# A change to a kernel

A Trainium2 kernel in raw Bass. Each change is traced through the code before it is run; then its result is given, and at the end why.

## The inputs

The reference program's inputs, by name, type and shape:

~~~text
x: float32 [2, 512, 128]
ctx_1024: float32 [2, 77, 128]
mask_1x1xSxS2_ik0: int32 [1, 1, 512, 77]
mask_1x1xSxS2_fk1: float32 [1, 1, 512, 77]
mask_BxS2_bk0: bool [2, 77]
L0_ffn_w_gate: float32 [384, 128]
L0_ffn_w_up: float32 [384, 128]
L0_ffn_w_down: float32 [128, 384]
L1_xattn_Wq: float32 [128, 128]
L1_xattn_bq: float32 [128]
L1_xattn_Wk: float32 [128, 128]
L1_xattn_bk: float32 [128]
L1_xattn_Wv: float32 [128, 128]
L1_xattn_bv: float32 [128]
L1_xattn_Wo: float32 [128, 128]
L1_xattn_bo: float32 [128]
L1_ffn_ln1_weight: float32 [128]
L1_ffn_ln1_bias: float32 [128]
L1_ffn_ln2_weight: float32 [128]
L1_ffn_ln2_bias: float32 [128]
L1_ffn_qkv_weight: float32 [256, 128]
L1_ffn_proj_weight: float32 [128, 128]
L1_ffn_router_weight: float32 [128, 8]
L1_ffn_moe_w1: float32 [8, 128, 512]
L1_ffn_moe_w2: float32 [8, 512, 128]
L2_xattn_Wq: float32 [128, 128]
L2_xattn_bq: float32 [128]
L2_xattn_Wk: float32 [128, 128]
L2_xattn_bk: float32 [128]
L2_xattn_Wv: float32 [128, 128]
L2_xattn_bv: float32 [128]
L2_xattn_Wo: float32 [128, 128]
L2_xattn_bo: float32 [128]
L2_ffn_Wqkv: float32 [6, 128, 3072]
L2_ffn_q_scale: float32 [6, 64]
L2_ffn_k_scale: float32 [6, 64]
L2_ffn_Wo: float32 [6, 1024, 128]
L2_ffn_ln_g: float32 [6, 128]
L2_ffn_ln_b: float32 [6, 128]
L2_ffn_W1: float32 [6, 128, 682]
L2_ffn_b1: float32 [6, 682]
L2_ffn_W2: float32 [6, 341, 128]
L2_ffn_b2: float32 [6, 128]
L3_xattn_g1: float32 [128]
L3_xattn_b1: float32 [128]
L3_xattn_g2: float32 [128]
L3_xattn_b2: float32 [128]
L3_xattn_Wq: float32 [128, 1024]
L3_xattn_Wkv: float32 [128, 2048]
L3_xattn_Wout: float32 [1024, 128]
L3_ffn_gamma: float32 [128]
L3_ffn_beta: float32 [128]
L3_ffn_router_w: float32 [8, 128]
L3_ffn_W1: float32 [8, 128, 512]
L3_ffn_W2: float32 [8, 512, 128]
~~~

## The kernel

This version passes the check below. Parts that the changes do not touch are left out, as marked.

~~~python
from contextlib import ExitStack
import numpy as np
import concourse.bass as bass
from concourse import mybir
F32 = mybir.dt.float32
F16 = mybir.dt.float16
BF16 = mybir.dt.bfloat16
I32 = mybir.dt.int32
U8 = mybir.dt.uint8
ALU = mybir.AluOpType
ACT = mybir.ActivationFunctionType
X = mybir.AxisListType.X
PARTS = 8
P = 128
B = 2
S = 512
T = B * S
NT = T // P
KC = 77
H = 16
EPS = 1e-5
BIG = 1e30
NEG = -1e30
SEG = 8
SC = S // SEG
STEPS = KC + SEG - 1
ROWS = SEG + KC + SEG
RING = 12
COPY = 4
assert STEPS % RING == 0 and RING % COPY == 0
DH = P // H
# ... lines 32 to 39 left out
DEPTH = 6
D2 = 64
WIN = 32
INNER = H * D2
# ... lines 44 to 55 left out
def build(nc, io):
    ctx = ExitStack()
    n = Tally()
    def sem(name):
        return ctx.enter_context(nc.semaphore(name))
    def sb(name, shape, dt=F32, at=None):
        return (at or ctx).enter_context(nc.sbuf_tensor(name, shape, dt))
    def dram(name, shape, dt=F32):
        return nc.dram_tensor(name, shape, dt, kind="Internal").ap()
    def view(ap, offset, dims):
        return bass.AP(tensor=ap.tensor, offset=offset, ap=dims)
    PS = ctx.enter_context(nc.psum_tensor("PS", [P, 8, 512], F32))
    x = sb("x", [P, B, S])
    xn = sb("xn", [P, B, S])
    xc = sb("xc", [P, B, S])
    sq = sb("sq", [P, B, S])
# ... lines 72 to 77 left out
    def const(name):
        a, w = C_AT[name]
        return cst[:, a:a + w]
# ... lines 81 to 83 left out
    ident = const("ident")
    loaded = sem("loaded")
    x_ready = sem("x_ready")
# ... lines 87 to 94 left out
        def link(self, eng, ins):
            ins.then_inc(self.s, 1)
            eng.wait_ge(self.s, n(self.who, self.s))
    order = Chain(vec_step)
    class Norm:
# ... lines 100 to 110 left out
        def wait(self, eng, who, halves=2):
# ... lines 112 to 139 left out
        def act(self, act):
# ... lines 141 to 144 left out
            _, rows = self.rows(self.parts[0])
            act.wait_ge(self.var_ready, n("act", self.var_ready))
            act.activation(rstd[0:rows, 0, :], PS[0:rows, self.banks[self.parts[0]], 0:64], ACT.Sqrt,
                           bias=cst[0:rows, C_AT["eps"][0]:C_AT["eps"][0] + 1]).then_inc(self.std_ready, 1)
        def dve(self, dve, src, dst, gamma=None, beta=None):
# ... lines 150 to 155 left out
            _, rows = self.rows(self.parts[0])
# ... lines 157 to 169 left out
    class Align:
# ... lines 171 to 245 left out
        def act(self, act):
            act.wait_ge(loaded, 16 * LOADS)
            for b in range(B):
                act.activation(self.dist[:, b, 0:P], ctxN[:, b, :], ACT.Square,
                               accum_out=self.aa[:, b:b + 1]).then_inc(self.aa_ready, 1)
# ... lines 251 to 279 left out
        def dve(self, dve):
# ... lines 281 to 291 left out
            with dve.Fori(0, STEPS // RING) as i:
                for k in range(RING):
                    now, last = self.ring[:, k, :], self.ring[:, (k - 1) % RING, :]
# ... lines 295 to 321 left out
            with dve.Fori(0, (KC - 1) // 4) as i:
                for k in range(4):
                    at = dve.snap(i * -4 + (KC - 1 - k))
                    dve.wait_ge(self.walked, i * 4 + k + 1)
                    dve.scalar_tensor_tensor(
                        self.pick[:, k % 2, :], iota[0:B, :], self.ent[:, bass.ds(at, 1)],
                        self.path[:, bass.ds(at, 1), :].rearrange("p a b -> p (a b)"), ALU.is_equal, ALU.mult,
                        accum_out=self.ent[:, bass.ds(at - 1, 1)]).then_inc(self.walked, 1)
# ... lines 330 to 479 left out
    class ContextAttention:
        COUNTS = dict(w_in=64, mask_ready=1, pads=1, kv_prod=3, kv_ready=3, kb_ready=2, vb_prod=6, vb_ready=6, q_prod=2,
                      q_ready=2, scores=NT, scores_read=NT, centred=NT, exps=NT, rden_ready=NT, probs=NT,
                      turned=3 * NT, pT_ready=3 * NT, mixed=NT, o_ready=2, out_prod=2)
# ... lines 484 to 490 left out
            self.mraw = sb(name("mraw"), [P, NT // B, KC], I32 if mask_is_int else F32, at=at)
# ... lines 492 to 500 left out
            self.pT = sb(name("pT"), [P, 2, HKC, P], at=at)
            self.o = sb(name("o"), [P, B, S], at=at)
            self.mx = sb(name("mx"), [P, 2, H], at=at)
            self.den = sb(name("den"), [P, 2, H], at=at)
            self.rden = sb(name("rden"), [P, 2, H], at=at)
# ... lines 506 to 517 left out
        def pe_prepare(self, pe):
# ... lines 519 to 526 left out
            for b in range(B):
                for c in range(HKC):
                    bank, at = 3 * b + c // 4, P * (c % 4)
# ... lines 530 to 533 left out
        def act_prepare(self, act):
            act.wait_ge(self.kv_prod, self.past["kv_prod"] + 1)
            act.activation(self.k[:, :, :].rearrange("p b k -> p (b k)"), PS[:, 0, 0:B * KC], ACT.Identity,
                           bias=column(self.tag + "_bk")).then_inc(self.kv_ready, 1)
# ... lines 538 to 635 left out
        def dve(self, dve):
            scale = float(1.0 / np.sqrt(np.float32(DH)))
# ... lines 638 to 923 left out
    class Stack:
        TILES = S // P
# ... lines 926 to 982 left out
        def load_w(self, sp, l, k):
            src = io["st_wqkv"][bass.ds(l, 1), :, INNER * k:INNER * k + INNER].rearrange("a p n -> p (a n)")
            sp.dma_start(self.wqkv[:, k, :], src).then_inc((self.wq_in, self.wk_in, self.wv_in)[k], 16)
        def load_f(self, sp, l):
            one = lambda name: io[name][bass.ds(l, 1)]
# ... lines 988 to 995 left out
        def sp_shift(self, sp, u):
            for t in range(4):
# ... lines 998 to 1004 left out
                for e in range(2):
                    for h in range(2):
                        first, count = 4 * t + 1 - h, 4 - (t == 3 and h == 0)
                        rows = slice(64 * e + WIN * h, 64 * e + WIN * h + WIN)
                        src = view(self.v_out, t * P * INNER + 512 * e, [[INNER, WIN], [WIN * INNER, count], [1, 512]])
# ... lines 1010 to 1032 left out
        def pe_proj(self, pe, u, t, ms):
# ... lines 1034 to 1036 left out
            for m in ms:
# ... lines 1038 to 1048 left out
                k, half = ((2, 0), (2, 1), (0, 0), (0, 1), (1, 0), (1, 1))[m]
# ... lines 1050 to 1059 left out
        def pe_turn(self, pe, u, t, g, number):
            pe.wait_ge(self.r_ready, (4 * u + t) * 4 + g + 1)
            if not isinstance(number, int) or number > 0:
                pe.wait_ge(self.evac, number)
            for j in range(4):
                mm = pe.transpose(PS[:, 7, P * j:P * j + P], self.r[:, t % 2, g, P * j:P * j + P], ident)
            mm.then_inc(self.turned, 1)
        def act_turn(self, act, u, t, g, number):
            act.wait_ge(self.turned, number + 1)
            src = PS[:, 7, :].rearrange("p (c n) -> p c n", c=4)
            c = 4 * (g % 2)
            dst = self.qT[:, c:c + 4, P * t:P * t + P] if g < 2 else self.kT[:, c:c + 4, WIN + P * t:WIN + P * t + P]
# ... lines 1072 to 1086 left out
        def dve_proj(self, dve, u, t, cs):
            T = 4 * u + t
            for c in cs:
                m, k = c + 2, c // 2
                ps = PS[:, 4 + m % 3, :]
# ... lines 1092 to 1148 left out
        def pe_scores(self, pe, u, t, number, between=None):
            T = 4 * u + t
            pe.wait_ge(self.evac, number)
            pe.wait_ge(self.sub_done, T + 1)
            for e in range(2):
                pe.matmul(PS[:, e, :], self.identb[:, :],
                          self.wmask[:, min(t, 1), :].unsqueeze(1).broadcast_to([P, 8, 2 * WIN]),
                          start=True, stop=False, skip_group_check=True)
            for e in range(2):
                if e == 1 and between is not None:
                    between()
                for c in range(8):
                    for w in range(4):
                        q = P * t + WIN * w
                        mm = pe.matmul(PS[WIN * w:WIN * w + WIN, e, D2 * c:D2 * c + D2],
                                       self.qT[64 * e:64 * e + 64, c, q:q + WIN],
                                       self.kT[64 * e:64 * e + 64, c, q:q + 2 * WIN],
                                       start=False, stop=(c == 7), skip_group_check=True,
                                       tile_position=(64 * e, WIN * w))
            mm.then_inc(self.scores, 1)
# ... lines 1169 to 1176 left out
        def act_turn_p(self, act, u, t, half, number):
            act.wait_ge(self.turned, number + 1)
            if half == 0:
                act.wait_ge(self.pv_done, 4 * u + t + 4)
            act.activation(self.pT[:, 4 * half:4 * half + 4, :], PS[:, 7, :].rearrange("p (c n) -> p c n", c=4),
                           ACT.Copy).then_inc(self.evac, 1)
        def pe_mix(self, pe, u, t, number):
            T = 4 * u + t
            pe.wait_ge(self.evac, number)
            pe.wait_ge(self.vshift[t], (u + 1) * 64)
            pe.wait_ge(self.on_ready, T + 1)
            pe.sem_inc(self.mix_begun, 1)
            for e in range(2):
                rows = slice(64 * e, 64 * e + 64)
                for c in range(8):
                    for w in range(4):
                        g = slice(WIN * w, WIN * w + WIN)
                        mm = pe.matmul(PS[g, 2 + e, D2 * c:D2 * c + D2], self.pT[rows, c, g],
                                       self.vv[rows, 4 * t + w, D2 * c:D2 * c + D2], start=True, stop=True,
                                       tile_position=(64 * e, WIN * w), skip_group_check=True)
            mm.then_inc(self.pv_done, 1)
        def pe_turn_o(self, pe, u, t, half, number):
# ... lines 1199 to 1203 left out
            mm.then_inc(self.turned, 1)
        def act_turn_o(self, act, u, t, half, number):
            act.wait_ge(self.turned, number + 1)
            act.activation(self.oT[:, 4 * half:4 * half + 4, P * t:P * t + P],
                           PS[:, 7, :].rearrange("p (c n) -> p c n", c=4), ACT.Copy).then_inc(self.evac, 1)
        def act_exp(self, act, u, t):
            act.wait_ge(self.sub_done, 4 * u + t + 2)
            act.activation(self.e[:, :, :, :], self.e[:, :, :, :], ACT.Exp, scale=8.0).then_inc(self.exps, 1)
        def dve_max(self, dve, u, t, number):
            T = 4 * u + t
            heads = lambda a: a.rearrange("p (e c) -> p e c", e=2)
            dve.wait_ge(self.scores, T + 1)
            ps = PS[:, 0:2, :].rearrange("p e (c k) -> p e c k", c=8)
            dve.tensor_reduce(heads(self.mx[:, :]), ps, X, ALU.max).then_inc(self.mx_ready, 1)
            dve.wait_ge(self.mx_ready, T + 1)
            dve.wait_ge(self.turned, number)
            dve.wait_ge(self.den_ready, T + 1)
            dve.tensor_tensor(self.e[:, :, :, :].rearrange("p c e k -> p e c k"), ps,
                              heads(self.mx[:, :]).unsqueeze(3).broadcast_to([P, 2, 8, 2 * WIN]),
                              ALU.subtract).then_inc(self.sub_done, 1)
        def dve_sum(self, dve, u, t):
            T = 4 * u + t
            dve.wait_ge(self.exps, T + 1)
# ... lines 1227 to 1230 left out
            dve.reciprocal(self.rden[:, t % 2, :], self.den[:, :]).then_inc(self.rden_ready, 1)
        def dve_out(self, dve, u, t, number):
            T = 4 * u + t
            dve.wait_ge(self.pv_done, T + 1 + 4)
            dve.wait_ge(self.rden_ready, T + 1)
            dve.wait_ge(self.turned, number)
            dve.tensor_tensor(self.on[:, :, :, :].rearrange("p c e d -> p e c d"),
                              PS[:, 2:4, :].rearrange("p e (c d) -> p e c d", c=8),
                              self.rden[:, t % 2, :].rearrange("p (e c) -> p e c", e=2).unsqueeze(3)
                              .broadcast_to([P, 2, 8, D2]), ALU.mult).then_inc(self.on_ready, 1)
# ... lines 1241 to 1246 left out
        def pe_mean(self, pe, u):
            pe.wait_ge(self.xf_ready, u + 1)
            pe.matmul(PS[:, 3, :], const("mean"), self.xf[:, :], start=True, stop=True).then_inc(self.mean, 1)
# ... lines 1250 to 1261 left out
        def pe_ffn(self, pe, u):
            pe.wait_ge(self.ffn_in, u + 1)
            for j, (a, w) in enumerate(self.CHUNKS):
                bank = 2 * (j % 2)
# ... lines 1266 to 1277 left out
        def act_ln_square(self, act, u):
            act.wait_ge(self.centred, u + 1)
            act.activation(sq[:, 0, :], xc[:, 0, :], ACT.Square).then_inc(self.lnsq, 1)
        def act_ln_root(self, act, u):
            act.wait_ge(self.var, u + 1)
            a = C_AT["eps"][0]
            act.activation(rstd[0:8, 0, :], PS[0:8, 3, 0:64], ACT.Sqrt, bias=cst[0:8, a:a + 1]).then_inc(self.std, 1)
        def act_ffn(self, act, u):
            for j, (a, w) in enumerate(self.CHUNKS):
# ... lines 1287 to 1289 left out
                act.activation(self.gel[0:w, j % 2, :], PS[0:w, 2 * (j % 2) + 1, :], ACT.Gelu,
                               bias=self.sv[0:w, 6 + j:7 + j]).then_inc(self.gelu, 1)
        def shift(self, dve, b, dst, signal):
            dve.tensor_copy(dst[0:64, :], x[0:64, b, :])
            dve.tensor_copy(dst[64:P, 1:], x[64:P, b, 0:S - 1]).then_inc(signal, 1)
        def dve_wo(self, dve, u):
            b = self.b_of(u)
            dve.wait_ge(self.wo_done, u + 1)
            dve.tensor_tensor(x[:, b, :], x[:, b, :], PS[:, 2, :], ALU.add).then_inc(self.xu_ready, 1)
# ... lines 1299 to 1304 left out
        def dve_ln_root(self, dve, u):
            dve.wait_ge(self.std, u + 1)
            dve.reciprocal(rstd[0:8, 1, :], rstd[0:8, 0, :]).then_inc(self.rstd, 1)
# ... lines 1308 to 1314 left out
        def dve_ffn(self, dve, u):
            b = self.b_of(u)
            for j, (a, w) in enumerate(self.CHUNKS):
                dve.wait_ge(self.gelu, u * 3 + j + 1)
                dve.scalar_tensor_tensor(self.hid[0:w, j, :], PS[0:w, 2 * (j % 2), :], self.sv[0:w, 3 + j:4 + j],
                                         self.gel[0:w, j % 2, :], ALU.add, ALU.mult).then_inc(self.act_ready, 1)
# ... lines 1321 to 1422 left out
        def act_slot(self, act, slot, nxt):
            u = self.at(slot)
            g = lambda with_next, last=None: self.group(u, with_next if nxt or last is None else last)
            ahead = lambda t, *ms: self.act_ahead(act, slot, nxt, t, ms)
            turn_p = lambda t, half, number: self.act_turn_p(act, u, t, half, number)
            turn_o = lambda t, half, number: self.act_turn_o(act, u, t, half, number)
# ... lines 1429 to 1487 left out
        def dve_slot(self, dve, slot, nxt, tables=None):
            u = self.at(slot)
            g = lambda with_next, last=None: self.group(u, with_next if nxt or last is None else last)
            ahead = lambda t, *cs: self.dve_ahead(dve, slot, nxt, t, cs)
            self.dve_sum(dve, u, 0)
            self.dve_max(dve, u, 1, g(2))
            self.dve_out(dve, u, 0, g(0))
# ... lines 1495 to 1499 left out
            self.dve_max(dve, u, 2, g(8))
            self.dve_out(dve, u, 1, g(10))
            self.dve_sum(dve, u, 2)
            ahead(1, 0, 1, 2, 3)
            self.dve_max(dve, u, 3, g(16, 12))
            self.dve_out(dve, u, 2, g(18, 14))
            self.dve_sum(dve, u, 3)
            ahead(2, 0, 1, 2, 3)
            self.dve_out(dve, u, 3, g(26, 18))
# ... lines 1509 to 1516 left out
            if nxt:
                self.dve_max(dve, self.at(nxt), 0, g(24))
# ... lines 1519 to 1528 left out
        def rounds(self, eng, body, last):
            with eng.Fori(0, DEPTH - 1) as i:
# ... lines 1531 to 1534 left out
            last((2 * L + 1, 1, L))
        def pe(self, pe):
            pe.wait_ge(self.c_in, 48)
            pe.wait_ge(self.set_up, 5)
            pe.sem_inc(self.pv_done, 4)
# ... lines 1540 to 1543 left out
            self.pe_scores(pe, u, 0, 4)
# ... lines 1545 to 1552 left out
        def dve(self, dve):
            for b in range(B):
                order.link(dve, dve.tensor_copy(xn[:, b, :], x[:, b, :]))
# ... lines 1556 to 1560 left out
            dve.sem_inc(self.sub_done, 1)
            dve.sem_inc(self.den_ready, 1)
            dve.sem_inc(self.on_ready, 1)
# ... lines 1564 to 1566 left out
            self.dve_max(dve, u, 0, 12)
            self.rounds(dve, lambda a, b, l: self.dve_slot(dve, a, b, l), lambda a: self.dve_slot(dve, a, None))
            dve.wait_ge(self.xs_ready, 2 * DEPTH + 2)
            for b in range(B):
                dve.tensor_tensor(x[:, b, :], x[:, b, :], xn[:, b, :], ALU.add).then_inc(x_ready, 1)
        def pool(self, pool):
            for k, what in enumerate((self.xs[64:P, :, 0:1], self.xf[64:P, 0:1], self.kT[:, :, 0:WIN],
                                      self.vv[0:WIN, 0, :], self.vv[64:64 + WIN, 0, :])):
                pool.memset(what, 0.0).then_inc(self.set_up, 1)
                pool.wait_ge(self.set_up, k + 1)
            for t in range(4):
                self.pool_proj(pool, 0, t)
            with pool.Fori(1, 2 * DEPTH) as u:
                for t in range(4):
                    self.pool_proj(pool, u, t)
# ... lines 1582 to 1628 stand in the diff
            pe.matmul(PS[:, 5, 0:B * KC], const("mean"), self.cc[:, 1, :], start=True, stop=True)\
              .then_inc(norm.var_ready, 1)
            pe.wait_ge(norm.rstd_ready, n("pe", norm.rstd_ready))
        def ctx_act(self, act):
            act.wait_ge(norm.centred, n("act", norm.centred))
            act.activation(self.cc[:, 1, :], self.cc[:, 0, :], ACT.Square).then_inc(norm.squared, 1)
            act.wait_ge(norm.var_ready, n("act", norm.var_ready))
            act.activation(self.cc[:, 2, :], PS[:, 5, 0:B * KC], ACT.Sqrt, bias=const("eps")).then_inc(norm.std_ready, 1)
        def ctx_dve(self, dve):
            dve.wait_ge(norm.mean_ready, n("dve", norm.mean_ready))
            dve.tensor_tensor(self.cc[:, 0, :], ctxT[:, :], PS[:, 5, 0:B * KC], ALU.subtract).then_inc(norm.centred, 1)
            dve.wait_ge(norm.std_ready, n("dve", norm.std_ready))
            order.link(dve, dve.reciprocal(self.cc[:, 2, :], self.cc[:, 2, :]))
# ... lines 1642 to 1674 stand in the diff
                for t in range(4):
                    mm = pe.matmul(PS[:, bank, P * t:P * t + P], xn[:, k - self.V0, P * t:P * t + P], wv,
                                   start=True, stop=True)
            else:
                for b in range(B):
# ... lines 1680 to 1836 stand in the diff
    quantised.stack.close()
    attend1 = ContextAttention("l1", True, 0)
    attend1.stack.close()
    pair = PairAttention()
    experts1 = Experts("m1", ACT.Gelu, 1.0, True, 0)
    experts1.stack.close()
    pair.stack.close()
    attend2 = ContextAttention("l2", False, 1)
    attend2.stack.close()
    stack = Stack()
    stack.stack.close()
    latents = LatentAttention()
    latents.stack.close()
    experts3 = Experts("m3", ACT.Silu, 1.5, False, 1)
# ... lines 1851 to 1853 left out
    out = io["out"]
    block = ctx.enter_context(nc.Block())
    @block.sync
    def _(sp):
        sp.dma_start(x[:, :, :], io["xT"]).then_inc(loaded, 16)
        sp.dma_start(cst[:, :], io["cst"]).then_inc(loaded, 16)
        sp.dma_start(ctxT[:, :], io["ctxT"]).then_inc(loaded, 16)
        sp.dma_start(ctxN[:, :, :], io["ctxN"]).then_inc(loaded, 16)
        sp.dma_start(vec[:, :], io["vec"]).then_inc(loaded, 16)
        sp.dma_start(row[:, :], io["row"]).then_inc(loaded, 16)
        align.sp(sp)
        sp.wait_ge(x_ready, 2)
        quantised.sp(sp)
        sp.wait_ge(x_ready, 4)
        attend1.sp(sp)
        sp.wait_ge(x_ready, 6)
        pair.sp(sp)
        experts1.sp(sp)
        sp.wait_ge(x_ready, 8)
        attend2.sp(sp)
        sp.wait_ge(x_ready, 10)
        stack.sp(sp)
        sp.wait_ge(x_ready, 12)
        latents.sp(sp)
        sp.wait_ge(x_ready, 14)
        experts3.sp(sp)
        sp.wait_ge(x_ready, 2 * PARTS)
# ... lines 1881 to 1883 left out
    def _(pool):
        align.pool(pool)
        pool.wait_ge(x_ready, 4)
        attend1.pool(pool)
        pool.wait_ge(x_ready, 6)
        experts1.pool(pool)
        pool.wait_ge(x_ready, 8)
        attend2.pool(pool)
        pool.wait_ge(x_ready, 10)
        stack.pool(pool)
    @block.scalar
    def _(act):
# ... lines 1896 to 1905 left out
        pair.act(act)
# ... lines 1907 to 1920 left out
    def _(pe):
# ... lines 1922 to 1924 left out
        norm.pe(pe, x, x_ready)
# ... lines 1926 to 1928 left out
        norm.pe(pe, x, x_ready)
        attend1.pe(pe)
        norm.pe(pe, x, x_ready)
        pair.pe(pe)
        experts1.pe(pe)
        attend2.pe_prepare(pe)
        norm.pe(pe, x, x_ready)
        attend2.pe(pe)
        norm.pe(pe, x, x_ready)
        stack.pe(pe)
        norm.pe(pe, x, x_ready)
# ... lines 1940 to 1943 left out
        norm.pe(pe, x, x_ready)
# ... lines 1945 to 1948 left out
    def _(dve):
        align.strips_dve(dve)
        dve.wait_ge(loaded, 16 * LOADS)
        norm.dve(dve, x, xn)
        align.dve(dve)
        norm.dve(dve, x, xn)
# ... lines 1955 to 1957 left out
        norm.dve(dve, x, xn)
        attend1.dve(dve)
        norm.dve(dve, x, pair.h0)
        pair.dve(dve)
        experts1.dve(dve, pair.h2)
        attend2.dve_prepare(dve)
        norm.dve(dve, x, xn)
# ... lines 1965 to 1970 left out
        norm.dve(dve, latents.h0, xn, column("la_g2"), column("la_b2"))
# ... lines 1972 to 1974 left out
        norm.dve(dve, h7, xn, column("m3_g"), column("m3_b"))
# ... lines 1976 to 1978 left out
    at, out = 0, {}
# ... lines 1980 to 1983 left out
C_AT, C_ALL = spans([("ident", P), ("mean", P), ("one", P), ("slide", 31), ("eps", 1), ("rinit", SC + 1),
# ... lines 1985 to 1993 left out
def constants():
    c = np.zeros((P, C_ALL), np.float32)
    def put(name, a):
        at, w = C_AT[name]
        c[:, at:at + w] = a
    put("ident", np.eye(P))
# ... lines 2000 to 2016 left out
    half = np.arange(0, D2, 2, dtype=np.float32)
    token = np.arange(S, dtype=np.float32)
    freqs = token[:, None] * (1.0 / np.float32(10000.0) ** (half / D2)).astype(np.float32)[None]
    scale = ((half + 0.4 * D2) / (1.4 * D2)).astype(np.float32)[None] ** ((token - S // 2) / (WIN // 2))[:, None]
    sign = np.where(np.arange(D2) < D2 // 2, -1.0, 1.0)[None]
    both = lambda m: np.concatenate([m, m], axis=1)
# ... lines 2023 to 2032 left out
def lay(inputs):
# ... lines 2034 to 2053 left out
    wv = w[:, :, 2 * INNER:].reshape(DEPTH, P, H // 2, 2, D2).transpose(0, 1, 3, 2, 4).reshape(DEPTH, P, INNER)
# ... lines 2055 to 2071 left out
def kernel(**inputs):
# ... lines 2073 to 2076 left out
    io = {k: nc.dram_tensor("in_" + k, a.shape, mybir.dt.from_np(a.dtype), kind="ExternalInput").ap()
          for k, a in arrays.items()}
    io["out"] = nc.dram_tensor("out_x", (P, B, S), F32, kind="ExternalOutput").ap()
# ... lines 2080 to 2083 left out
~~~

## The check

Each version is built for the chip and then run in the instruction-level simulator with its race detector on. The run must end, and the outputs must be finite and agree with the reference within bounds. A version can fail by a data race, a semaphore race, a deadlock, NaN or inf, wrong values, a read of memory that it has not written, or a refusal by the build. The simulator fills memory that was never written with NaN and refuses most reads of bytes that still belong to an earlier tile.

## Change 1, to the kernel above

~~~diff
--- before.py
+++ after.py
@@ -1582,47 +1582,48 @@
     class LatentAttention:
         KEYS = S + KC
         TK = S // P + 1
-        UNITS, GROUPS, PIECES = 16, 4, 8
+        PAIRS = INNER // P
+        TILES = B * S // P
+        STEPS = PAIRS * TILES
+        PIECES = 8
         WAS = dict(w_in=16, proj=5, act_took=1, dve_took=2, scores=2, maxed=1, exps=1, mixed=1, out_prod=2,
-                   turned=2, pT_ready=1, mask_set=2)
-        FREE = dict(exps=2, turned=2, pT_ready=1, mixed=2, oT_ready=1)
+                   turned=2, pT_main=1, mask_set=2)
         def __init__(self):
             at = self.stack = ExitStack()
             s = lambda name, shape, dt=F32: sb("la_" + name, shape, dt, at=at)
             self.h0 = s("h0", [P, B, S])
-            self.wo = s("wo", [P, INNER // P, P])
-            self.wc = s("wc", [P, 3, P])
-            self.mraw = s("mraw", [1, B * KC], U8)
-            self.mneg = s("mneg", [1, B * KC])
-            self.mnegb = s("mnegb", [1, B * KC], BF16)
-            self.oneb = s("oneb", [1, P], BF16)
+            self.wo = s("wo", [P, self.PAIRS, P])
+            self.wc = s("wc", [P, self.PAIRS, 3, P])
+            self.mraw = s("mraw", [D2 + 1, B * KC], U8)
+            self.mneg = s("mneg", [D2 + 1, B * KC])
+            self.mnegb = s("mnegb", [D2 + 1, B * KC], BF16)
+            self.oneb = s("oneb", [P, P], BF16)
             self.cc = s("cc", [P, 3, B * KC])
             self.cn = s("cn", [P, B * KC])
-            self.q = s("q", [P, B, S])
-            self.k = s("k", [P, B, self.KEYS])
-            self.v = s("v", [P, B, self.TK, P])
-            self.p = s("p", [P, 2, self.KEYS])
+            self.q = s("q", [P, 2, B, S])
+            self.k = s("k", [P, 2, B, self.KEYS])
+            self.v = s("v", [P, 2, B, self.TK, P])
+            self.p = s("p", [P, 2, 2, self.KEYS])
             self.pT = s("pT", [P, 2, 2, self.TK, 2 * P])
-            self.nmx = s("nmx", [P, self.UNITS])
-            self.den = s("den", [P, self.UNITS])
-            self.rden = s("rden", [P, self.UNITS])
-            self.oT = s("oT", [P, INNER // P, B, S])
+            self.nmx = s("nmx", [P, 4, 2])
+            self.den = s("den", [P, 4, 2])
+            self.rden = s("rden", [P, 4, 2])
+            self.sums = s("sums", [P, 2, 2 * P])
+            self.oT = s("oT", [P, self.PAIRS, B, S])
             self.w_in, self.proj, self.act_took, self.dve_took = pair.w_in, pair.prod, pair.q_ready, pair.v_ready
             self.scores, self.maxed, self.exps, self.mixed = pair.scores, pair.centred, pair.exps, pair.mixed
-            self.out_prod, self.turned, self.pT_ready = pair.out_prod, pair.qk_ready, pair.s1_ready
+            self.out_prod, self.turned, self.pT_main = pair.out_prod, pair.qk_ready, pair.s1_ready
             self.mask_set = pair.h2_ready
-            self.wc_in, self.oT_ready, self.rdens, self.sums_ready = [
-                sem("la_" + what) for what in ("wc_in", "oT_ready", "rdens", "sums_ready")]
+            self.wc_in, self.oT_ready, self.rdens, self.sums_ready, self.pT_other = [
+                sem("la_" + what) for what in ("wc_in", "oT_ready", "rdens", "sums_ready", "pT_other")]
         def c(self, what, k):
-            return self.WAS.get(what, 0) + self.FREE.get(what, 0) + k
+            return self.WAS.get(what, 0) + k
         def sp(self, sp):
+            sp.dma_start(self.wc[:, 0, :, :], io["la_wc"][0]).then_inc(self.wc_in, 16)
+            for r in (0, D2):
+                sp.dma_start(self.mraw[r:r + 1, :], io["la_mask"]).then_inc(self.w_in, 16)
+            sp.dma_start(self.wc[:, 1:, :, :], io["la_wc"][1:].rearrange("i p k n -> p i k n")).then_inc(self.wc_in, 16)
             sp.dma_start(self.wo[:, :, :], io["la_wo"]).then_inc(self.w_in, 16)
-            sp.dma_start(self.mraw[:, :], io["la_mask"]).then_inc(self.w_in, 16)
-            sp.dma_start(self.wc[:, :, :], io["la_wc"][0]).then_inc(self.wc_in, 16)
-            with sp.Fori(0, INNER // P - 1) as i:
-                sp.wait_ge(self.proj, i * self.PIECES + self.c("proj", self.PIECES))
-                sp.dma_start(self.wc[:, :, :], io["la_wc"][bass.ds(i + 1, 1)].rearrange("a p k n -> p (a k) n"))\
-                  .then_inc(self.wc_in, 16)
         def ctx_pe(self, pe):
             pe.matmul(PS[:, 5, 0:B * KC], const("mean"), ctxT[:, :], start=True, stop=True).then_inc(norm.mean_ready, 1)
             pe.wait_ge(norm.squared, n("pe", norm.squared))
@@ -1642,33 +1643,40 @@
             order.link(dve, dve.tensor_tensor(self.cc[:, 0, :], self.cc[:, 0, :], self.cc[:, 2, :], ALU.mult))
             dve.tensor_scalar(self.cn[:, :], self.cc[:, 0, :], column("la_g1"), column("la_b1"), ALU.mult, ALU.add)\
                .then_inc(norm.rstd_ready, 1)
-            dve.wait_ge(self.w_in, self.WAS["w_in"] + 32)
-            order.link(dve, dve.tensor_copy(self.mneg[:, :], self.mraw[:, :]))
-            order.link(dve, dve.tensor_scalar(self.mneg[:, :], self.mneg[:, :], -NEG, NEG, ALU.mult, ALU.add))
-            dve.tensor_copy(self.mnegb[:, :], self.mneg[:, :])
-            dve.tensor_copy(self.oneb[:, :], const("one")[0:1, :]).then_inc(self.mask_set, 1)
-        def unit(self, u):
-            return u // 8, (u // 2) % 4, u % 2
-        def span(self, u):
-            return PS[:, 2 * (u % 2):2 * (u % 2) + 2, :].rearrange("p b n -> p (b n)")[:, 0:self.KEYS]
-        Q0, K0, Q1, K1, KCTX, V0, V1, VCTX = range(8)
-        BANK = (0, 1, 2, 3, 4, 5, 4, 5)
-        def piece(self, k):
-            ps = PS[:, self.BANK[k], :]
+            dve.wait_ge(self.w_in, self.c("w_in", 48))
+            for r in (0, D2):
+                one = slice(r, r + 1)
+                order.link(dve, dve.tensor_copy(self.mneg[one, :], self.mraw[one, :]))
+                order.link(dve, dve.tensor_scalar(self.mneg[one, :], self.mneg[one, :], -NEG, NEG, ALU.mult, ALU.add))
+                dve.tensor_copy(self.mnegb[one, :], self.mneg[one, :])
+            dve.tensor_copy(self.oneb[:, :], const("one")).then_inc(self.mask_set, 1)
+        def span(self, e):
+            return PS[:, 2 * e:2 * e + 2, :].rearrange("p b n -> p (b n)")[:, 0:self.KEYS]
+        def tile(self, v):
+            return v // self.TILES, (v % self.TILES) // 4, v % 4
+        K0, K1, Q0, Q1, V0, V1, KCTX, VCTX = range(8)
+        DVE_PIECES, ACT_PIECES = (K0, K1, KCTX, VCTX), (Q0, Q1, V0, V1)
+        FIRST_BANK = tuple(range(8))
+        def bank(self, i, k):
+            return self.FIRST_BANK[k] if i == 0 else 4
+        def piece(self, i, k):
+            ps, a = PS[:, self.bank(i, k), :], i % 2
             if k in (self.Q0, self.Q1):
-                return self.q[:, k // 2, :], ps, 0.125
+                return self.q[:, a, k - self.Q0, :], ps, 0.125
             if k in (self.K0, self.K1):
-                return self.k[:, k // 2, 0:S], ps, 1.0
+                return self.k[:, a, k - self.K0, 0:S], ps, 1.0
             if k == self.KCTX:
-                return self.k[:, :, S:], ps[:, 0:B * KC].rearrange("p (b k) -> p b k", b=B), 1.0
+                return self.k[:, a, :, S:], ps[:, 0:B * KC].rearrange("p (b k) -> p b k", b=B), 1.0
             if k in (self.V0, self.V1):
-                return self.v[:, k - self.V0, 0:4, :], ps.rearrange("p (t n) -> p t n", t=4), 1.0
-            return self.v[0:KC, :, 4, :], ps[0:KC, 0:B * P].rearrange("p (b n) -> p b n", b=B), 1.0
-        def pe_piece(self, pe, k):
-            wq, wk, wv = [self.wc[:, j, :] for j in range(3)]
-            bank = self.BANK[k]
-            if k in (self.Q0, self.Q1, self.K0, self.K1):
-                mm = pe.matmul(PS[:, bank, :], (wq, wk)[k % 2], xn[:, k // 2, :], start=True, stop=True)
+                return self.v[:, a, k - self.V0, 0:4, :], ps.rearrange("p (t n) -> p t n", t=4), 1.0
+            return self.v[0:KC, a, :, 4, :], ps[0:KC, 0:B * P].rearrange("p (b n) -> p b n", b=B), 1.0
+        def pe_piece(self, pe, i, k):
+            wq, wk, wv = [self.wc[:, i, j, :] for j in range(3)]
+            bank = self.bank(i, k)
+            if k in (self.Q0, self.Q1):
+                mm = pe.matmul(PS[:, bank, :], wq, xn[:, k - self.Q0, :], start=True, stop=True)
+            elif k in (self.K0, self.K1):
+                mm = pe.matmul(PS[:, bank, :], wk, xn[:, k - self.K0, :], start=True, stop=True)
             elif k == self.KCTX:
                 mm = pe.matmul(PS[:, bank, 0:B * KC], wk, self.cn[:, :], start=True, stop=True)
             elif k in (self.V0, self.V1):
@@ -1680,157 +1688,186 @@
                     mm = pe.matmul(PS[0:KC, bank, P * b:P * b + P], self.cn[:, KC * b:KC * b + KC], wv,
                                    start=True, stop=True)
             mm.then_inc(self.proj, 1)
+        def took(self, i, k):
+            if k in self.ACT_PIECES:
+                return self.act_took, self.c("act_took", 4 * i + self.ACT_PIECES.index(k) + 1)
+            return self.dve_took, self.c("dve_took", 4 * i + self.DVE_PIECES.index(k) + 1)
         def act_piece(self, act, i, k):
-            act.wait_ge(self.proj, i * self.PIECES + self.c("proj", k + 1))
-            dst, src, scale = self.piece(k)
+            act.wait_ge(self.proj, self.c("proj", self.PIECES * i + k + 1))
+            dst, src, scale = self.piece(i, k)
             act.activation(dst, src, ACT.Copy, scale=scale).then_inc(self.act_took, 1)
         def dve_piece(self, dve, i, k):
-            dve.wait_ge(self.proj, i * self.PIECES + self.c("proj", k + 1))
-            dst, src, _ = self.piece(k)
+            dve.wait_ge(self.proj, self.c("proj", self.PIECES * i + k + 1))
+            dst, src, _ = self.piece(i, k)
             dve.tensor_copy(dst, src).then_inc(self.dve_took, 1)
-        def pe_scores(self, pe, i, u):
-            b, t, e = self.unit(u)
-            at, h = 2 * (u % 2), slice(64 * e, 64 * e + 64)
-            pe.wait_ge(self.exps, i * self.UNITS + self.c("exps", u - 1))
-            pe.matmul(PS[:, at, :], self.q[h, b, P * t:P * t + P], self.k[h, b, 0:S], start=True, stop=True)
-            pe.matmul(PS[:, at + 1, 0:KC], self.q[h, b, P * t:P * t + P], self.k[h, b, S:], start=True, stop=False)
-            pe.matmul(PS[:, at + 1, 0:KC], self.oneb[:, :], self.mnegb[:, KC * b:KC * b + KC],
-                      start=False, stop=True).then_inc(self.scores, 1)
-        def pe_mix(self, pe, i, g):
-            b, half = divmod(g, 2)
-            at = 2 * P * half
-            pe.wait_ge(self.rdens, i * (self.UNITS // 2) + 2 * g + 2)
-            if half == 0:
-                pe.wait_ge(self.oT_ready, i * B + self.c("oT_ready", b))
-            pe.wait_ge(self.pT_ready, i * self.UNITS + self.c("pT_ready", 4 * g + 4))
+        def pe_scores(self, pe, v):
+            i, b, t = self.tile(v)
+            a, half = i % 2, S // 2
+            if i and t == 0:
+                for k in (self.K0 + b, self.Q0 + b, self.KCTX):
+                    pe.wait_ge(*self.took(i, k))
+            if v:
+                pe.wait_ge(self.exps, self.c("exps", 2 * v))
+            span = [self.span(e) for e in range(2)]
+            rows = [slice(D2 * e, D2 * e + D2) for e in range(2)]
+            q = [self.q[rows[e], a, b, P * t:P * t + P] for e in range(2)]
+            for j in range(2):
+                for e in (1, 0):
+                    pe.matmul(span[e][:, half * j:half * j + half], q[e],
+                              self.k[rows[e], a, b, half * j:half * j + half], start=True, stop=True,
+                              skip_group_check=True)
+            for e in (1, 0):
+                pe.matmul(span[e][:, S:], q[e], self.k[rows[e], a, b, S:], start=True, stop=False,
+                          skip_group_check=True)
+            for e in (1, 0):
+                one = slice(D2 * e, D2 * e + 1)
+                pe.matmul(span[e][:, S:], self.oneb[one, :], self.mnegb[one, KC * b:KC * b + KC],
+                          start=False, stop=True, skip_group_check=True).then_inc(self.scores, 1)
+        def pe_turn(self, pe, v):
+            pe.wait_ge(self.exps, self.c("exps", 2 * v + 2))
+            i, k = divmod(v, self.TILES)
+            if v:
+                pe.wait_ge(self.pT_main, self.c("pT_main", v))
+                pe.wait_ge(self.pT_other, v)
+            if i < self.PAIRS - 1:
+                pe.wait_ge(*self.took(i + 1, k))
+            for e in (1, 0):
+                for k in range(4):
+                    mm = pe.transpose(PS[:, 4 + 3 * e, P * k:P * k + P], self.p[:, v % 2, e, P * k:P * k + P], ident)
+                if e:
+                    mm.then_inc(self.turned, 1)
+                mm = pe.transpose(PS[0:KC, 5, P * e:P * e + P], self.p[:, v % 2, e, S:], ident)
+            mm.then_inc(self.turned, 1)
+        def pe_sums(self, pe, g):
+            pe.wait_ge(self.rdens, 2 * g + 2)
+            if g:
+                pe.wait_ge(self.oT_ready, g)
             for k in range(2):
                 for e in range(2):
-                    u = 4 * g + 2 * k + e
-                    pe.matmul(PS[64 * e:64 * e + 64, 7, at + P * k:at + P * k + P],
-                              self.rden[:, u:u + 1].broadcast_to([P, D2]), ident, start=True, stop=True,
+                    u = (2 * g + k) % 4
+                    pe.matmul(PS[64 * e:64 * e + 64, 6, 256 + P * k:256 + P * k + P],
+                              self.rden[:, u, e:e + 1].broadcast_to([P, D2]), ident, start=True, stop=True,
                               skip_group_check=True, tile_position=(0, 64 * e))
-            for k in range(self.TK):
+        def pe_mix(self, pe, g, chunks):
+            i, b, t = self.tile(2 * g)
+            a = i % 2
+            if chunks[0] == 0:
+                pe.wait_ge(self.pT_main, self.c("pT_main", 2 * g + 2))
+                pe.wait_ge(self.pT_other, 2 * g + 2)
+                if i and t == 0:
+                    pe.wait_ge(*self.took(i, self.V0 + b))
+                    pe.wait_ge(*self.took(i, self.VCTX))
+            for k in chunks:
                 w = P if k < self.TK - 1 else KC
                 for e in range(2):
-                    mm = pe.matmul(PS[64 * e:64 * e + 64, 6, at:at + 2 * P], self.v[0:w, b, k, 64 * e:64 * e + 64],
+                    mm = pe.matmul(PS[64 * e:64 * e + 64, 6, 0:2 * P], self.v[0:w, a, b, k, 64 * e:64 * e + 64],
                                    self.pT[0:w, g % 2, e, k, :], start=(k == 0), stop=(k == self.TK - 1),
                                    skip_group_check=True, tile_position=(0, 64 * e))
-            mm.then_inc(self.mixed, 1)
+            if chunks[-1] == self.TK - 1:
+                mm.then_inc(self.mixed, 1)
+        def pe_out(self, pe, b, chunks):
+            for c in chunks:
+                mm = pe.matmul(PS[:, 2 * b, :], self.wo[:, c, :], self.oT[:, c, b, :],
+                               start=(c == 0), stop=(c == self.PAIRS - 1))
+            if chunks[-1] == self.PAIRS - 1:
+                mm.then_inc(self.out_prod, 1)
         def pe(self, pe):
             norm.wait(pe, "pe")
-            pe.wait_ge(self.w_in, self.WAS["w_in"] + 32)
-            pe.sem_inc(self.turned, self.FREE["turned"])
-            pe.sem_inc(self.mixed, self.FREE["mixed"])
             pe.wait_ge(self.mask_set, self.c("mask_set", 1))
             pe.wait_ge(self.wc_in, 16)
-            for k in range(4):
-                self.pe_piece(pe, k)
-            with pe.Fori(0, INNER // P - 1) as i:
-                self.pe_pair(pe, i, True)
-            self.pe_pair(pe, INNER // P - 1, False)
-            pe.wait_ge(self.oT_ready, self.c("oT_ready", INNER // P * B))
-            for b in range(B):
-                for c in range(INNER // P):
-                    mm = pe.matmul(PS[:, b, :], self.wo[:, c, :], self.oT[:, c, b, :],
-                                   start=(c == 0), stop=(c == INNER // P - 1))
-                mm.then_inc(self.out_prod, 1)
-        def pe_pair(self, pe, i, more):
-            pe.wait_ge(self.pT_ready, i * self.UNITS + self.c("pT_ready", 0))
-            self.pe_piece(pe, self.KCTX)
-            self.pe_piece(pe, self.V0)
-            pe.wait_ge(self.dve_took, i * 4 + self.c("dve_took", 1))
-            pe.wait_ge(self.act_took, i * 4 + self.c("act_took", 3))
-            self.pe_scores(pe, i, 0)
-            self.pe_piece(pe, self.V1)
-            pe.wait_ge(self.dve_took, i * 4 + self.c("dve_took", 2))
-            self.pe_scores(pe, i, 1)
-            pe.wait_ge(self.dve_took, i * 4 + self.c("dve_took", 3))
-            self.pe_piece(pe, self.VCTX)
-            pe.wait_ge(self.act_took, i * 4 + self.c("act_took", 4))
-            pe.wait_ge(self.dve_took, i * 4 + self.c("dve_took", 4))
-            for u in range(self.UNITS):
-                pe.wait_ge(self.pT_ready, i * self.UNITS + self.c("pT_ready", u))
-                pe.wait_ge(self.exps, i * self.UNITS + self.c("exps", u + 1))
-                for k in range(self.TK):
-                    w = P if k < self.TK - 1 else KC
-                    mm = pe.transpose(PS[0:w, 4 + k // 4, P * (k % 4):P * (k % 4) + P],
-                                      self.p[:, u % 2, P * k:P * k + w], ident)
-                mm.then_inc(self.turned, 1)
-                if u + 2 < self.UNITS:
-                    self.pe_scores(pe, i, u + 2)
-                elif more:
-                    if u == self.UNITS - 2:
-                        pe.wait_ge(self.wc_in, i * 16 + 32)
-                    self.pe_piece(pe, 2 * (u % 2))
-                    self.pe_piece(pe, 2 * (u % 2) + 1)
-                if u % 4 == 0 and u:
-                    self.pe_mix(pe, i, u // 4 - 1)
-            self.pe_mix(pe, i, self.GROUPS - 1)
+            for k in range(self.PIECES):
+                self.pe_piece(pe, 0, k)
+            for k in range(self.PIECES):
+                pe.wait_ge(*self.took(0, k))
+            pe.wait_ge(self.wc_in, 32)
+            for v in range(self.STEPS):
+                self.pe_scores(pe, v)
+                if v:
+                    self.pe_turn(pe, v - 1)
+                g = v // 2
+                if v % 2 and g >= 1:
+                    self.pe_sums(pe, g - 1)
+                    self.pe_mix(pe, g - 1, (0, 1))
+                if v % 2 == 0 and g >= 2:
+                    self.pe_mix(pe, g - 2, (2, 3, 4))
+                i, k = divmod(v, self.TILES)
+                if i < self.PAIRS - 1:
+                    if v:
+                        pe.wait_ge(self.pT_main, self.c("pT_main", v))
+                    if k == self.V0:
+                        pe.wait_ge(self.mixed, self.c("mixed", 4 * i))
+                    self.pe_piece(pe, i + 1, k)
+            last = self.STEPS // 2 - 1
+            early, late = tuple(range(self.PAIRS - 1)), (self.PAIRS - 1,)
+            self.pe_mix(pe, last - 1, (2, 3, 4))
+            self.pe_turn(pe, self.STEPS - 1)
+            self.pe_out(pe, 0, early)
+            self.pe_out(pe, 1, early)
+            self.pe_sums(pe, last)
+            self.pe_mix(pe, last, (0, 1))
+            self.pe_mix(pe, last, (2, 3, 4))
+            self.pe_out(pe, 0, late)
+            pe.wait_ge(self.oT_ready, last + 1)
+            self.pe_out(pe, 1, late)
         def act(self, act):
-            act.sem_inc(self.exps, self.FREE["exps"])
-            self.act_piece(act, 0, self.Q0)
-            self.act_piece(act, 0, self.Q1)
-            with act.Fori(0, INNER // P - 1) as i:
-                self.act_pair(act, i, True)
-            self.act_pair(act, INNER // P - 1, False)
-        def act_pair(self, act, i, more):
-            self.act_piece(act, i, self.KCTX)
-            self.act_piece(act, i, self.V1)
-            for u in range(self.UNITS):
-                act.wait_ge(self.maxed, i * self.UNITS + self.c("maxed", u + 1))
-                act.wait_ge(self.turned, i * self.UNITS + self.c("turned", u - 1))
-                act.activation(self.p[:, u % 2, :], self.span(u), ACT.Exp, bias=self.nmx[:, u:u + 1],
-                               accum_out=self.den[:, u:u + 1]).then_inc(self.exps, 1)
-                if u == 9:
-                    self.act_sums(act, i, 0)
-            if more:
-                self.act_piece(act, i + 1, self.Q0)
-                self.act_piece(act, i + 1, self.Q1)
-            self.act_sums(act, i, 1)
-        def act_sums(self, act, i, b):
-            act.wait_ge(self.mixed, i * self.GROUPS + self.c("mixed", 2 * b + 2))
-            act.activation(sq[:, b, :], PS[:, 7, :], ACT.Copy).then_inc(self.sums_ready, 1)
+            for k in self.ACT_PIECES:
+                self.act_piece(act, 0, k)
+            for v in range(self.STEPS + 3):
+                i, k = divmod(v - 1, self.TILES)
+                if v and i < self.PAIRS - 1 and k in self.ACT_PIECES:
+                    self.act_piece(act, i + 1, k)
+                if v < self.STEPS:
+                    for e in (1, 0):
+                        act.wait_ge(self.maxed, self.c("maxed", 2 * v + 2 - e))
+                        act.activation(self.p[:, v % 2, e, :], self.span(e), ACT.Exp, bias=self.nmx[:, v % 4, e:e + 1],
+                                       accum_out=self.den[:, v % 4, e:e + 1]).then_inc(self.exps, 1)
+                if 1 <= v <= self.STEPS:
+                    self.act_turned(act, v - 1)
+                if v % 2 == 0 and v >= 4:
+                    self.act_sums(act, v // 2 - 2)
+        def act_turned(self, act, u):
+            g, at = u // 2, P * (u % 2)
+            act.wait_ge(self.turned, self.c("turned", 2 * u + 1))
+            if u % 2 == 0 and g >= 2:
+                act.wait_ge(self.mixed, self.c("mixed", g - 1))
+            act.activation(self.pT[:, g % 2, 1, 0:4, at:at + P], PS[:, 7, :].rearrange("p (k q) -> p k q", k=4),
+                           ACT.Copy).then_inc(self.pT_other, 1)
+        def act_sums(self, act, g):
+            act.wait_ge(self.mixed, self.c("mixed", g + 1))
+            act.activation(self.sums[:, g % 2, :], PS[:, 6, 256:512], ACT.Copy).then_inc(self.sums_ready, 1)
         def dve(self, dve):
-            dve.sem_inc(self.pT_ready, self.FREE["pT_ready"])
-            dve.sem_inc(self.oT_ready, self.FREE["oT_ready"])
-            self.dve_piece(dve, 0, self.K0)
-            self.dve_piece(dve, 0, self.K1)
-            with dve.Fori(0, INNER // P - 1) as i:
-                self.dve_pair(dve, i, True)
-            self.dve_pair(dve, INNER // P - 1, False)
-            for b in range(B):
-                dve.wait_ge(self.out_prod, self.WAS["out_prod"] + b + 1)
-                dve.tensor_tensor(x[:, b, :], x[:, b, :], PS[:, b, :], ALU.add).then_inc(x_ready, 1)
-        def dve_pair(self, dve, i, more):
-            self.dve_piece(dve, i, self.V0)
-            self.dve_max(dve, i, 0)
-            self.dve_max(dve, i, 1)
-            self.dve_piece(dve, i, self.VCTX)
-            for u in range(self.UNITS):
-                g, e = u // 4, u % 2
-                dve.wait_ge(self.turned, i * self.UNITS + self.c("turned", u + 1))
-                if u % 4 == 0:
-                    dve.wait_ge(self.mixed, i * self.GROUPS + self.c("mixed", g - 1))
-                at = P * ((u // 2) % 2)
-                dve.tensor_copy(self.pT[:, g % 2, e, 0:4, at:at + P], PS[:, 4, :].rearrange("p (k q) -> p k q", k=4))
-                dve.tensor_copy(self.pT[0:KC, g % 2, e, 4, at:at + P], PS[0:KC, 5, 0:P]).then_inc(self.pT_ready, 1)
-                if u + 2 < self.UNITS:
-                    self.dve_max(dve, i, u + 2)
-                if e == 1:
-                    dve.reciprocal(self.rden[:, u - 1:u + 1], self.den[:, u - 1:u + 1]).then_inc(self.rdens, 1)
-                if u == 9:
-                    self.dve_out(dve, i, 0)
-            if more:
-                self.dve_piece(dve, i + 1, self.K0)
-                self.dve_piece(dve, i + 1, self.K1)
-            self.dve_out(dve, i, 1)
-        def dve_out(self, dve, i, b):
-            dve.wait_ge(self.sums_ready, i * B + b + 1)
-            dve.tensor_tensor(self.oT[:, bass.ds(i, 1), b, :].rearrange("p a s -> p (a s)"), PS[:, 6, :],
-                              sq[:, b, :], ALU.mult).then_inc(self.oT_ready, 1)
-        def dve_max(self, dve, i, u):
-            dve.wait_ge(self.scores, i * self.UNITS + self.c("scores", u + 1))
-            dve.tensor_reduce(self.nmx[:, u:u + 1], self.span(u), X, ALU.max, negate=True).then_inc(self.maxed, 1)
+            for k in self.DVE_PIECES:
+                self.dve_piece(dve, 0, k)
+            for v in range(self.STEPS + 3):
+                i, k = divmod(v - 1, self.TILES)
+                if v and i < self.PAIRS - 1 and k in self.DVE_PIECES:
+                    self.dve_piece(dve, i + 1, k)
+                if v < self.STEPS:
+                    for e in (1, 0):
+                        dve.wait_ge(self.scores, self.c("scores", 2 * v + 2 - e))
+                        dve.tensor_reduce(self.nmx[:, v % 4, e:e + 1], self.span(e), X, ALU.max, negate=True)\
+                           .then_inc(self.maxed, 1)
+                if 1 <= v <= self.STEPS:
+                    self.dve_turned(dve, v - 1)
+                if v % 2 == 0 and v >= 4:
+                    self.dve_out(dve, v // 2 - 2)
+            for b in range(B):
+                dve.wait_ge(self.out_prod, self.c("out_prod", b + 1))
+                dve.tensor_tensor(x[:, b, :], x[:, b, :], PS[:, 2 * b, :], ALU.add).then_inc(x_ready, 1)
+        def dve_turned(self, dve, u):
+            g, at = u // 2, P * (u % 2)
+            dve.wait_ge(self.turned, self.c("turned", 2 * u + 2))
+            if u % 2 == 0 and g >= 2:
+                dve.wait_ge(self.mixed, self.c("mixed", g - 1))
+            dve.tensor_copy(self.pT[:, g % 2, 0, 0:4, at:at + P], PS[:, 4, :].rearrange("p (k q) -> p k q", k=4))
+            dve.tensor_copy(self.pT[0:KC, g % 2, :, 4, at:at + P],
+                            PS[0:KC, 5, 0:2 * P].rearrange("p (e q) -> p e q", e=2)).then_inc(self.pT_main, 1)
+            dve.reciprocal(self.rden[:, u % 4, :], self.den[:, u % 4, :]).then_inc(self.rdens, 1)
+        def dve_out(self, dve, g):
+            i, b, t = self.tile(2 * g)
+            dve.wait_ge(self.sums_ready, g + 1)
+            dve.tensor_tensor(self.oT[:, i, b, P * t:P * t + 2 * P], PS[:, 6, 0:256], self.sums[:, g % 2, :], ALU.mult)\
+               .then_inc(self.oT_ready, 1)
     align = Align()
     align.stack.close()
     quantised = Quantised()
~~~

### Trace

1. Hunks in order.
   - Constants: `UNITS`, `GROUPS` and `FREE` give way to `PAIRS`=8, `TILES`=8, `STEPS`=64; `pT_ready` splits into `pT_main` and a new `pT_other`.
   - Buffers: `wc` holds all eight pairs; `q`, `k`, `v`, `p` get a second slot; the mask tiles get rows 0 and 64; `sums` is new.
   - `sp`: the loop paced by `proj` goes; `wc[:,0]`, two `mraw` rows, `wc[:,1:]` and `wo` are issued straight through.
   - `ctx_dve`: mask prepared on rows 0 and 64, `w_in` target 64.
   - Pieces: banks 0 to 7 for pair 0, bank 4 later.
   - Scores: banks 0-1 and 2-3; turns: banks 4, 5, 7; mix and sums: bank 6.
   - `act`, `dve`: software pipeline over v = 0..66.
   - Output: banks 0 and 2.

2. Shapes. `la_wc` was read as `"a p k n -> p (a k) n"`, so `"i p k n -> p i k n"` over seven pairs fits `wc[:, 1:, :, :]`, partitions outermost. `wc` is 8·3·128·4 = 12288 B. The listed tiles come to about 117 KB per partition; constants and other live tiles are partly unprinted, so no total is formed. `span(e)` is 589 wide: 512 in bank 2e and 77 in bank 2e+1, and each matmul stays in one bank.

3. Mask legality. `oneb[one, :]` and `mnegb[one, ...]` both start at partition 0 or 64, matching `q[rows[e]]`. Rows 0 and 64 are the only ones read, and in `mnegb` both are written by the loop over `(0, D2)`. Does `mask_set` cover the DMA? The count is 16 + 48 = 64, namely old 16, two `mraw` and `wo`: every increment, so no subset reaches it. The later read of `wo` is covered through `mask_set` as well.

4. `wc_in`. `sp` issues `wc[:, 0]` with `then_inc(self.wc_in, 16)`, then two `mraw` loads, then `wc[:, 1:]` with `then_inc(self.wc_in, 16)`. No wait stands between them. The PE does `pe.wait_ge(self.wc_in, 16)`, multiplies with `wc[:, 0]`, and only later does `pe.wait_ge(self.wc_in, 32)`. Can something other than the first load raise the count to 16? The Trainium skill's DMA page states that a DMA posts +1 from each engine as it finishes, that completion is not FIFO per issuing engine, and that two DMAs in flight on one semaphore let an intermediate wait pass early. Early engines of the second load, added to fifteen of the first, make 16 while one share of `wc[:, 0]` is still missing.

5. Is that window closed elsewhere? Before the wait, the PE waits for `norm.wait` and `mask_set`. `mask_set` depends on `w_in` 64, hence on `mraw` and `wo`, issued around and after the `wc` loads; their completion proves nothing about `wc[:, 0]`. The removed `sp.wait_ge(self.proj, i * self.PIECES + self.c("proj", self.PIECES))` kept the second increment behind the first's consumers: `proj` is posted only after PE had passed its wait for 16. Nothing printed replaces it. The wait for 16 can be met by different increments, and the race detector sees a read of `wc[:, 0]` behind it. The finding stands; the other places follow.

6. Bank 4 pieces. At v=0, `piece(1,0)` follows all eight `took(0, k)`. At v=9 it waits `pT_main` for turns 0..8, so DVE has read bank 4; `pe_turn(9)` then waits `took(2,1)`. At v=55 the piece is VCTX of pair 7, awaited by `pe_turn(55)`. `DVE_PIECES` and `ACT_PIECES` are both in rising k, so the thresholds match execution order.

7. Slot reuse. Pair i+1 overwrites K slot (i+1)%2 from v=8i; the scores of pair i-1 ended at 8i-1, and `scores(8i)` waits `exps` 16i. For V, at k=4 PE waits `mixed` 4i, covering all groups of pair i-1. `p[:, v%2]` is overwritten by exp(v) after `maxed`, fed by `scores(v)`, which the PE issues after `pe_turn(v-2)`; the tensor page says matmuls complete in program order. Closed.

8. `pT`, `rden`, `den`. `dve_turned(2g)` and `act_turned(2g)` wait `mixed` g-1, so mix g-2 and its sums are done before `pT[g%2]` and `rden` are rewritten. `den[v%4]` is rewritten only after `maxed` for v, later on DVE's queue than the reciprocal of v-4.

9. Bank 6. `pe_sums(g)` waits `oT_ready` g, after ACT and DVE read group g-1. `dve_out(g)` waits `sums_ready` g+1, so it does not read beside ACT. The mix's chunks (0,1) and (2,3,4) have no other bank 6 write between them: sums(0) and chunks (0,1) at v=3, the rest at v=4.

10. Deadlock? PE at v=4 finishes mix(0), and ACT and DVE at v=4 run sums and out 0. PE's piece at v waits `dve_turned(v-1)`, which precedes `dve_out` on DVE and needs `turned` 2v, already posted. `dve_turned(2g)` at DVE step 2g+1 needs mix g-2, done at PE step 2g. At the tail, `dve_turned(63)` and `dve_out(30)` run at step 64, and `pe_sums(31)` waits `rdens` 64 and `oT_ready` 31. Step 66 gives `dve_out(31)`. No cycle appears.

11. Output. `pe_out(0, early)` and `pe_out(1, early)` together need groups 0..27; `pe_sums(30)` already awaited `oT_ready` 30. Late b=0 needs groups 28 and 29, under `oT_ready` 31; late b=1 waits 32. Banks 0 and 2 are free because `pe_turn(63)` waited `exps` 128.

12. Weighing. The pipeline, banks and slots close on printed waits. The one open place is the shared `wc_in`: two unordered loads and an intermediate wait for 16. The semaphore fault is met at the first piece, ahead of any value error. Stale weights would be its consequence, but the ambiguous wait comes first. Some doubt remains over whether the detector treats two loads from one issuer as ordered. The forecast is a semaphore race.

Verdict before the run: it fails with a semaphore race (chance of passing: 22 in 100).

### Result

The version passed the check. It also gave the right result on a Trainium2 chip.

## Why change 1 passed

A near version failed with a data race:

~~~text
PsumBankConflict: PSUM bank conflict (core 0): PE WRITE(PS) and the earlier DVE READ(PS) both use PSUM bank 4, partitions 0-31, and nothing orders them: the earlier instruction is DVE instruction #1970 and engine PE is only synchronized with DVE instructions through #1969.
Prior Instruction I-13066 : DVE TensorCopy wait:S[pa_prod]>=14 out=[dt.float32@la_k_set+1178:[[2356, 128], [1, 512]]] in=[dt.float32@PS_set+2048:[[4096, 128], [1, 512]]]  update:S[pa_v_ready]++1
[cut]
~~~

From that version to this one:

~~~diff
--- before.py
+++ after.py
@@ -1727,13 +1727,9 @@
             pe.wait_ge(self.exps, self.c("exps", 2 * v + 2))
             i, k = divmod(v, self.TILES)
-            if v == 0:
-                for k in range(self.PIECES):
-                    pe.wait_ge(*self.took(0, k))
-            else:
+            if v:
                 pe.wait_ge(self.pT_main, self.c("pT_main", v))
                 pe.wait_ge(self.pT_other, v)
-                if (v - 1) // self.TILES < self.PAIRS - 1:
-                    i, k = divmod(v - 1, self.TILES)
-                    pe.wait_ge(*self.took(i + 1, k))
+            if i < self.PAIRS - 1:
+                pe.wait_ge(*self.took(i + 1, k))
             for e in (1, 0):
                 for k in range(4):
~~~

The weakest spot is bank 4, shared by each later pair's projection piece and by the turn of the probabilities. At step v the PE runs `pe_turn(v - 1)` and then `pe_piece(pe, i + 1, k)` for that same v, so the next bank 4 write after piece v is `pe_turn(v)`, one step later. It must therefore await the reader of piece v. The line is `pe.wait_ge(*self.took(i + 1, k))` with `divmod(v, self.TILES)`.

The near version awaited piece v-1 instead, and at v == 0 only the `took(0, k)` set. Its message fits. `pa_prod` >= 14 is 5 + 8 + 0 + 1, piece K0 of pair 1. `PS_set+2048` is bank 4, and `la_k_set+1178` is slot 1, b = 0. PE was ordered only through #1969, one short of #1970. The message does not name the PE write; likely it is a transpose of `pe_turn(0)`. In the passing version `pe_turn(0)` waits for `dve_took` 7, exactly that copy.

In the other direction, piece v waits `pT_main` v, which DVE posts after reading bank 4. The rule that a PE write and a DVE read of one bank need an order comes from the message and from the Trainium skill's PSUM page.

The trace in hindsight. Step 6 closed bank 4 correctly. Steps 4 and 5 went wrong, and step 12 repeated them as "the one open place" and built its forecast on them. They isolated `pe.wait_ge(self.wc_in, 16)` and held that the completion of `mraw` and `wo` "proves nothing about `wc[:, 0]`".

The PE first waits for `mask_set`, which follows `dve.wait_ge(self.w_in, self.c("w_in", 48))`. That target of 64 includes all 16 increments of `wo`, which `sp` issues last. The DMA page says an increment lands only after every earlier write from its SDMA engine, across queues. `wo` has 128 partitions, so it likely uses all 16 engines (the layout of `la_wo` is not printed). If so, both `wc` loads have landed before the wait for 16, and that wait adds nothing. That page's warning that completion is not FIFO per issuing engine, which step 4 cites, is about a later k = 1 DMA and does not fit a later k = 16 one.

How the detector orders these loads is not printed; the chip result shows only that this run was right.

To carry over. When a PSUM bank is shared by interleaved producers, check that each overwrite awaits the reader of the write issued just before it, not the one a step earlier. Before calling an intermediate DMA count ambiguous, check whether an earlier wait already covers a later load issued on the same queue and on all 16 engines.
